# Transformer layer: causal attention, layer norms and a gated multi-layer MLP

A Trainium2 kernel in raw Bass, and a series of changes to it. Each change is traced through the code, then its result is given.

The kernel runs a transformer layer over B batches: layer norm, latent attention with a causal mask and a row maximum, a norm and residual add, then an MLP with its own norms and residual add, done in G groups of BANK columns. Each engine has one hand-ordered queue: the tensor engine does matmuls and transposes, the scalar engine exponentials, activations and rounding copies, the vector engine statistics, normalisation and low parts, and Pool the `pow` steps and residual adds. Attention steps are pipelined: while batch b is attended, batch b + 1 is prepared, and `o_sb[p]`, `lat_hh[p]` and similar buffers alternate by parity. The engines are ordered only by counting semaphores such as `o_ready`, `post_ready`, `o_ln_ready` and `both_ready`, whose thresholds are computed from the batch or group number. `x_sb` holds the input and is updated in place by `add_x1` and `add_y` before it is stored.

## The inputs

The reference program's inputs, by name, type and shape:

~~~text
L0_attn_hidden_states: float32 [8, 1024, 128]
L0_attn_W_basis: float32 [64, 128]
L0_attn_W_v: float32 [128, 128]
L0_attn_b_v: float32 [128]
L0_attn_W_o: float32 [128, 128]
L0_attn_b_o: float32 [128]
L0_ffn_w1_w: float32 [512, 128]
L0_ffn_w1_s: float32 [512]
L0_ffn_w2_w: float32 [512, 128]
L0_ffn_w2_s: float32 [512]
L0_ffn_h1_w: float32 [512, 512]
L0_ffn_h1_s: float32 [512]
L0_ffn_h2_w: float32 [512, 512]
L0_ffn_h2_s: float32 [512]
L0_ffn_w3_w: float32 [128, 512]
L0_ffn_w3_s: float32 [128]
~~~

## The kernel

This version passes the check below. Parts that the changes do not touch are left out, as marked.

~~~python
from contextlib import ExitStack
import concourse.bass as bass
from concourse import mybir
F32 = mybir.dt.float32
F32R = mybir.dt.float32r
BF16 = mybir.dt.bfloat16
I32 = mybir.dt.int32
U32 = mybir.dt.uint32
ALU = mybir.AluOpType
ACT = mybir.ActivationFunctionType
AX_X = mybir.AxisListType.X
P = 128
BANK = 512
EPS = 1e-5
NEG = -3.0e38
def layer_kernel(nc, x, w_basis_dup_t, w_v, w_o_t, b_v, b_o, w_mlp_t, s_mlp, s_down, out):
    T = x.shape[1]
    B = x.shape[0]
    C = x.shape[2]
    R = w_basis_dup_t.shape[1] // 2
    HID = w_mlp_t.shape[1]
    KC = HID // P
    NT = T // P
    HALVES = T // BANK
    G = B * T // BANK
    GT = BANK // P
    SCALE = float(R) ** -0.5
# ... lines 28 to 30 left out
    NCH = len(chunks)
# ... lines 32 to 36 left out
    NMX = len(max_chunks)
    W1, W2, WH1, WH2, W3 = 0, 1, 2, 2 + KC, 2 + 2 * KC
    WK = W3 + 1
    W_STEP = 3
    w_late = range(W_STEP * (B // 2 - 1), WK)
    assert w_mlp_t.shape[0] == WK * P and KC * C == HID
    with ExitStack() as ctx:
        def sb(name, shape, dt=F32, scope=ctx):
            return scope.enter_context(nc.sbuf_tensor(name, shape, dt))
        def sem(name):
            return ctx.enter_context(nc.semaphore(name))
# ... lines 48 to 109 left out
        with ExitStack() as one:
            ps = lambda name, shape: one.enter_context(nc.psum_tensor(name, shape, F32))
# ... lines 112 to 115 left out
        with ExitStack() as two:
            ps = lambda name, shape: two.enter_context(nc.psum_tensor(name, shape, F32))
# ... lines 118 to 127 left out
        out_stored = sem("out_stored")
        setup_pe = sem("setup_pe")
        setup_dve = sem("setup_dve")
        pool_step = sem("pool_step")
        w_hi_ready = sem("w_hi_ready")
        w_lo_ready = sem("w_lo_ready")
        flag_step = sem("flag_step")
        ln1_step = sem("ln1_step")
        ln1_var = sem("ln1_var")
        ln1_rstd = sem("ln1_rstd")
        ln1_ready = sem("ln1_ready")
        xn_ready = sem("xn_ready")
        xn_dve_ready = sem("xn_dve_ready")
        t_done = sem("t_done")
        xt_ready = sem("xt_ready")
        lat_done = sem("lat_done")
        hi_ready = sem("hi_ready")
        hm_ready = sem("hm_ready")
        lo_ready = sem("lo_ready")
        val_done = sem("val_done")
        val_ready = sem("val_ready")
        max_scores_done = sem("max_scores_done")
        max_ready = sem("max_ready")
        max_joined = sem("max_joined")
        max_row_done = sem("max_row_done")
# ... lines 153 to 158 left out
        post_var = sem("post_var")
        post_ready = sem("post_ready")
        o_ln_ready = sem("o_ln_ready")
        x1_ready = sem("x1_ready")
        both_step = sem("both_step")
# ... lines 164 to 189 left out
            def __init__(self, eng, semaphore, base):
                self.eng, self.sem, self.value = eng, semaphore, base
            def then(self, ins):
                ins.then_inc(self.sem, 1)
                self.value = self.value + 1
                self.eng.wait_ge(self.sem, self.value)
# ... lines 196 to 205 left out
        AGGREGATE_STEPS = 2
        x_cols, y_cols = slice(0, GT), slice(GT, 2 * GT)
        LN1_STEPS = 2 + AGGREGATE_STEPS
        POST_STEPS = 1 + AGGREGATE_STEPS + 1
        BOTH_STEPS = 1 + AGGREGATE_STEPS
        block = ctx.enter_context(nc.Block())
        @block.sync
        def _(sp):
            xr = x.rearrange("b (t p) c -> b p t c", p=P)
            def load_x(b, b_dram):
                sp.dma_start(x_sb[:, bass.ts(b, NT), :], xr[b_dram]).then_inc(x_loaded, 16)
            load_x(0, 0)
            for dst, src in ((w_basis[:], w_basis_dup_t), (w_v_sb[:], w_v), (w_o_sb[:], w_o_t),
                             (b_v_col[:], b_v), (b_o_bc[:], b_o.to_broadcast([P, C]))):
                sp.dma_start(dst, src).then_inc(w_attn_loaded, 16)
            for b in range(1, B):
                sp.wait_ge(x_loaded, 16 * b)
                load_x(b, b)
                if b == 2:
                    sp.dma_start(w_raw[:], w_mlp_t.rearrange("(k p) n -> p k n", p=P)).then_inc(w_mlp_loaded, 16)
            sp.dma_start(scales[:], s_mlp).then_inc(s_loaded, 16)
            sp.dma_start(s_down_col[:], s_down).then_inc(s_loaded, 16)
            outr = out.rearrange("b (h t p) c -> (b h) p t c", p=P, t=GT)
            with sp.Fori(0, G) as g:
                sp.wait_ge(out_ready, g + 1)
                sp.dma_start(outr[bass.ds(g, 1)].rearrange("g p t c -> (g p) t c"),
                             x_sb[:, bass.ts(g, GT), :]).then_inc(out_stored, 16)
            sp.wait_ge(out_stored, 16 * G)
        @block.gpsimd
        def _(pool):
# ... lines 236 to 251 left out
            def copy_hm(b, p):
                for h in range(HALVES):
                    s = slice(h * BANK, (h + 1) * BANK)
                    pool.wait_ge(hi_ready, HALVES * b + h + 1)
                    pool.tensor_tensor(lat_hm[p][0:R, s], lat_hh[p][0:R, s].bitcast(F32),
                                       ones[0:R, 0:1].to_broadcast([R, BANK]),
                                       ALU.mult).then_inc(hm_ready, 1)
            def rstd1(b):
                pool.wait_ge(ln1_var, b + 1)
                pool.tensor_tensor(ln_rstd[:], ln_var[:], minus_half[:], ALU.pow).then_inc(ln1_rstd, 1)
            def rstd_post(b):
                pool.wait_ge(post_var, b + 1)
                pool.tensor_tensor(post_rstd[:], post_v[:], minus_half[:], ALU.pow).then_inc(post_ready, 1)
            def add_x1(b):
                pool.wait_ge(o_ln_ready, b + 1)
                xs = x_sb[:, bass.ts(b, NT), :]
                pool.tensor_tensor(xs, xs, o_ln[:], ALU.add).then_inc(x1_ready, 1)
            def rstd_both(n, cols=slice(None)):
                pool.wait_ge(both_var, n + 1)
                pool.tensor_tensor(ln_rstd[:, cols], ln_var[:, cols], minus_half[:, cols],
                                   ALU.pow).then_inc(both_ready, 1)
            def lo_weights(k):
                pool.wait_ge(w_hi_ready, k + 1)
                w = bass.ds(k, 1)
                pool.tensor_tensor(w_lo[:, w], w_raw[:, w], w_hi[:, w].bitcast(F32),
                                   ALU.subtract).then_inc(w_lo_ready, 1)
# ... lines 278 to 280 left out
            copy_hm(0, 0)
            def step(b, p, weights=(), first=False, last=False):
                if not first:
                    rstd_post(b - 1)
                copy_hm(b + 1, 1 - p)
                for k in weights:
                    lo_weights(k)
                if last:
                    rstd_both(0)
                else:
                    rstd1(b + 2)
                if not first:
                    add_x1(b - 1)
            step(0, 0, [0, 1], first=True)
            step(1, 1, [2])
            with pool.Fori(1, B // 2 - 1) as i:
                step(2 * i, 0, [W_STEP * i, W_STEP * i + 1])
                step(2 * i + 1, 1, [W_STEP * i + 2])
            step(B - 2, 0, w_late, last=True)
            rstd_post(B - 2)
            add_x1(B - 2)
            def add_y(g):
                pool.wait_ge(y_ln_ready, g + 1)
                xs = x_sb[:, bass.ts(g, GT), :]
                pool.tensor_tensor(xs, xs, y_ln[:], ALU.add).then_inc(out_ready, 1)
            rstd_both(1, x_cols)
            rstd_post(B - 1)
            rstd_both(2, x_cols)
            add_x1(B - 1)
            with pool.Fori(2, G - 2) as g:
                rstd_both(g + 1)
                add_y(g - 2)
            for g in range(G - 2, G + 2):
                rstd_both(g + 1, y_cols)
                add_y(g - 2)
        @block.scalar
        def _(act):
            def normalise(b, h, halves=1):
                if h == 0:
                    act.wait_ge(ln1_ready, b + 1)
                for t in half_tiles[h]:
                    ins = act.activation(xn[:, t, :], x_sb[:, bass.ds(b * NT + t, 1), :],
                                         ACT.Identity, bias=ln_bias[:, t:t + 1], scale=ln_rstd[:, t:t + 1])
                ins.then_inc(xn_ready, halves)
            def copy_xt(b):
                for h in range(HALVES):
                    act.wait_ge(t_done, HALVES * b + h + 1)
                    act.copy(xt[:, h * BANK:(h + 1) * BANK], ps_prep[:, h, :]).then_inc(xt_ready, 1)
            def round_lat(b, p, h):
                act.wait_ge(lat_done, HALVES * b + h + 1)
                act.copy(lat_hh[p][:, h * BANK:(h + 1) * BANK], ps_prep[:, h, :]).then_inc(hi_ready, 1)
            def exp(b, j):
                for n, (jj, q, width) in enumerate(chunks):
                    if jj == j:
                        act.wait_ge(scores_done, NCH * b + n + 1)
                        at = probs_at[j] + q - j * P
                        act.activation(probs[:, at:at + width], ps_s[:, n % 2, 0:width], ACT.Exp,
                                       scale=SCALE).then_inc(probs_ready, 1)
            def copy_o(b, p, t):
                act.wait_ge(o_done, NT * b + t + 1)
                act.copy(o_sb[p][:, t, :], ps_o[:, t % 2, 0:C + 1]).then_inc(o_ready, 1)
            def copy_max_row(b, p, bank):
                for h in range(HALVES):
                    act.wait_ge(max_row_done, HALVES * b + h + 1)
                    act.mul(lat_hm[p][R:R + 1, h * BANK:(h + 1) * BANK], bank[R:R + 1, h, :],
                            -1.0).then_inc(max_row_ready, 1)
            def hi_weights(k):
                act.wait_ge(w_mlp_loaded, 16)
                w = bass.ds(k, 1)
                act.copy(w_hi[:, w], w_raw[:, w]).then_inc(w_hi_ready, 1)
            def round_xt(g):
                act.wait_ge(t2_done, g + 1)
                act.copy(xt_hi[:, 0, :], ps_t[:].rearrange("p t c -> p (t c)")).then_inc(xt2_hi_ready, 1)
            def step(b, p, first=False, prep=True, norm=True, weights=()):
                if prep and not first:
                    copy_xt(b + 1)
                exp(b, 0)
                if prep and not first:
                    round_lat(b + 1, 1 - p, 0)
                exp(b, 1)
                if prep and not first:
                    round_lat(b + 1, 1 - p, 1)
                exp(b, 2)
                copy_o(b, p, 0)
                exp(b, 3)
                copy_o(b, p, 1)
                if not prep:
                    round_xt(0)
                for k in weights:
                    hi_weights(k)
                copy_o(b, p, 2)
                exp(b, 4)
                copy_o(b, p, 3)
                exp(b, 5)
                if norm:
                    normalise(b + 2, 0)
                copy_o(b, p, 4)
                exp(b, 6)
                if norm:
                    normalise(b + 2, 1)
                if prep:
                    copy_o(b, p, 5)
                exp(b, 7)
                if prep:
                    copy_o(b, p, 6)
                    copy_max_row(b + 1, 1 - p, ps_prep)
                    copy_o(b, p, 7)
            normalise(0, 0, HALVES)
            copy_xt(0)
            round_lat(0, 0, 0)
            round_lat(0, 0, 1)
            normalise(1, 0)
            normalise(1, 1)
            copy_xt(1)
            round_lat(1, 1, 0)
            round_lat(1, 1, 1)
            copy_max_row(0, 0, ps_o)
            step(0, 0, first=True, weights=[0, 1])
            step(1, 1, weights=[2])
            with act.Fori(1, B // 2 - 1) as i:
                step(2 * i, 0, weights=[W_STEP * i, W_STEP * i + 1])
                step(2 * i + 1, 1, weights=[W_STEP * i + 2])
            step(B - 2, 0, norm=False, weights=w_late)
            step(B - 1, 1, prep=False, norm=False)
            def silu(g, c):
                act.wait_ge(g_done, KC * g + c + 1)
                act.activation(gate[:, c % 2, :], ps_g[:, c % 2, :], ACT.Silu,
                               scale=scales[:, 0, c:c + 1]).then_inc(gate_ready, 1)
            def hi_h1(g, c):
                act.wait_ge(gated, KC * g + c + 1)
                act.copy(h1_hi[:, c, :], h1_full[:, c, :]).then_inc(h1_hi_ready, 1)
            def gelu2(g, c):
                act.wait_ge(h2_done, KC * g + c + 1)
                if c >= 2:
                    act.wait_ge(h2_ready, KC * g + c - 1)
                act.activation(h2_full[:, c % 2, :], ps_h[:, c % 2, :], ACT.Gelu,
                               scale=scales[:, 2, c:c + 1]).then_inc(h2_act, 1)
            def hi_h2(g, c):
                act.wait_ge(h2_act, KC * g + c + 1)
                act.copy(h2_hi[:, c, :], h2_full[:, c % 2, :]).then_inc(h2_hi_ready, 1)
            def gelu3(g, c):
                act.wait_ge(h3_done, KC * g + c + 1)
                if c >= 2:
                    act.wait_ge(h3_ready, KC * g + c - 1)
                act.activation(h3_full[:, c % 2, :], ps_h[:, c % 2, :], ACT.Gelu,
                               scale=scales[:, 3, c:c + 1]).then_inc(h3_act, 1)
            def hi_h3(g, c):
                act.wait_ge(h3_act, KC * g + c + 1)
                act.copy(h3_hi[:, c, :], h3_full[:, c % 2, :]).then_inc(h3_hi_ready, 1)
            def scale_y(g):
                act.wait_ge(y_done, g + 1)
                act.activation(yt[:], ps_y[:].rearrange("p t n -> p (t n)"), ACT.Copy,
                               scale=s_down_col[:, 0:1]).then_inc(yt_ready, 1)
            def mlp_step(g, has_t=True, has_3=True, has_y=True, last_o=False):
                silu(g, 0)
                silu(g, 1)
                if last_o:
                    copy_o(B - 1, 1, NT - 3)
                if has_3:
                    hi_h2(g - 1, KC - 1)
                if has_y:
                    scale_y(g - 2)
                hi_h1(g, 0)
                silu(g, 2)
                hi_h1(g, 1)
                silu(g, 3)
                hi_h1(g, 2)
                if last_o:
                    copy_o(B - 1, 1, NT - 2)
                if has_3:
                    gelu3(g - 1, 0)
                hi_h1(g, 3)
                if last_o:
                    copy_o(B - 1, 1, NT - 1)
                if has_3:
                    gelu3(g - 1, 1)
                    hi_h3(g - 1, 0)
                if has_t:
                    round_xt(g + 1)
                if has_3:
                    hi_h3(g - 1, 1)
                    for c in range(2, KC):
                        gelu3(g - 1, c)
                        hi_h3(g - 1, c)
                for c in range(KC):
                    gelu2(g, c)
                    if c < KC - 1:
                        hi_h2(g, c)
            act.wait_ge(s_loaded, 32)
            mlp_step(0, has_3=False, has_y=False, last_o=True)
            mlp_step(1, has_y=False)
            with act.Fori(2, G - 1) as g:
# ... lines 473 to 481 left out
        def _(v):
# ... lines 483 to 489 left out
            def ln1_stats(b, half):
                if half == 0:
                    v.wait_ge(x_loaded, 16 * (b + 1))
                for t in half_tiles[half]:
                    ins = v.bn_stats(bn[:, t, :], x_sb[:, bass.ds(b * NT + t, 1), :])
                ins.then_inc(ln1_step, 1)
            def ln1_variance(b):
                v.wait_ge(ln1_step, LN1_STEPS * b + 2)
                aggregate(v, Steps(v, ln1_step, LN1_STEPS * b + 2), bn[:], ln_mean[:], ln_var[:],
                          ln_t[:], EPS).then_inc(ln1_var, 1)
            def ln1_scale(b):
                v.wait_ge(ln1_rstd, b + 1)
                v.scalar_tensor_tensor(out=ln_bias[:], in0=ln_mean[:], scalar=-1.0, in1=ln_rstd[:],
                                       op0=ALU.mult, op1=ALU.mult).then_inc(ln1_ready, 1)
            def lo_lat(b, p):
                for h in range(HALVES):
                    s = slice(h * BANK, (h + 1) * BANK)
                    v.wait_ge(hi_ready, HALVES * b + h + 1)
                    v.tensor_copy(lat_hl[p][0:R, s], lat_hh[p][0:R, s])
                    v.tensor_tensor(lat_hl[p][R:P, s], ps_prep[R:P, h, :],
                                    lat_hh[p][R:P, s].bitcast(F32), ALU.subtract)
                    v.tensor_tensor(lat_l1[p][0:R, s], ps_prep[0:R, h, :],
                                    lat_hh[p][0:R, s].bitcast(F32), ALU.subtract).then_inc(lo_ready, 1)
            def bias_values(b, p, h):
                v.wait_ge(val_done, HALVES * b + h + 1)
                n = BANK // P
                v.tensor_tensor(values[p][:, h * n:(h + 1) * n, 0:C],
                                ps_prep[:, h, :].rearrange("p (t c) -> p t c", c=C),
                                b_vo_bc[:].unsqueeze(1).to_broadcast([P, n, C]),
                                ALU.add).then_inc(val_ready, 1)
            def take_max(b, n):
                t, k, width = max_chunks[n]
                v.wait_ge(max_scores_done, NMX * b + n + 1)
                v.reduce_max(row_max[:, k // BANK, t:t + 1], ps_max[:, n % 2, 0:width],
                             AX_X).then_inc(max_ready, 1)
            def join_max(b):
                v.wait_ge(max_ready, NMX * (b + 1))
                two = slice(BANK // P, NT)
                v.tensor_tensor(row_max[:, 0, two], row_max[:, 0, two], row_max[:, 1, two],
                                ALU.max).then_inc(max_joined, 1)
            def post_stats(b, p, tiles):
                for t in tiles:
                    v.wait_ge(o_ready, NT * b + t + 1)
                    ins = v.bn_stats(post_bn[:, t, :], o_sb[p][:, t, 0:C])
                return ins
            def post_variance(b, p, ins):
                st = Steps(v, post_step, POST_STEPS * b)
                st.then(ins)
                r = o_sb[p][:, :, C]
                v.scalar_tensor_tensor(out=post_r2[:], in0=r, scalar=EPS, in1=r,
                                       op0=ALU.mult, op1=ALU.mult)
                st.then(aggregate(v, st, post_bn[:], post_mean[:], post_v[:], post_t[:], 0.0))
                v.tensor_tensor(post_v[:], post_v[:], post_r2[:], ALU.add).then_inc(post_var, 1)
            def post_normalise(b, p, tiles):
                for t in tiles:
                    ins = v.tensor_scalar(o_ln[:, t, :], o_sb[p][:, t, 0:C], post_mean[:, t:t + 1],
                                          post_rstd[:, t:t + 1], ALU.subtract, ALU.mult)
                if tiles[-1] == NT - 1:
                    ins.then_inc(o_ln_ready, 1)
            def prep_step(b, p, first=False, last=False):
                if last:
                    stats = (x1_stats(0, 0), x1_stats(1, GT))[1]
                else:
                    ln1_stats(b + 2, 0)
                    ln1_stats(b + 2, 1)
                if not first:
                    post_variance(b - 1, 1 - p, post_stats(b - 1, 1 - p, range(NT - 2, NT)))
                lo_lat(b + 1, 1 - p)
                take_max(b + 1, 0)
                take_max(b + 1, 1)
                bias_values(b + 1, 1 - p, 0)
                bias_values(b + 1, 1 - p, 1)
                take_max(b + 1, 2)
                take_max(b + 1, 3)
                if last:
                    both_variance(0, stats)
                else:
                    ln1_variance(b + 2)
                take_max(b + 1, 4)
                if not first:
                    v.wait_ge(post_ready, b)
                    post_normalise(b - 1, 1 - p, half_tiles[0])
                take_max(b + 1, 5)
                if not last:
                    ln1_scale(b + 2)
                take_max(b + 1, 6)
                post_stats(b, p, range(0, 3))
                for n in range(7, 10):
                    take_max(b + 1, n)
                post_stats(b, p, range(3, 5))
                for n in range(10, NMX):
                    take_max(b + 1, n)
                join_max(b + 1)
                if not first:
                    post_normalise(b - 1, 1 - p, half_tiles[1])
                post_stats(b, p, range(5, NT - 2))
            def x1_stats(g, first):
                for t in range(GT):
                    ins = v.bn_stats(bn[:, first + t, :], x_sb[:, bass.ds(g * GT + t, 1), :])
                return ins
            def both_variance(n, ins, cols=slice(None)):
                st = Steps(v, both_step, BOTH_STEPS * n)
                st.then(ins)
                aggregate(v, st, bn[:, cols], ln_mean[:, cols], ln_var[:, cols], ln_t[:, cols],
                          EPS).then_inc(both_var, 1)
            def normalise_x1(g, first=0):
                for t in range(GT):
# ... lines 597 to 601 left out
            def lo_xt(g):
                v.wait_ge(xt2_hi_ready, g + 1)
                v.tensor_tensor(xt_lo[:, 0, :], ps_t[:].rearrange("p t c -> p (t c)"),
                                xt_hi[:, 0, :].bitcast(F32), ALU.subtract).then_inc(xt2_ready, 1)
            def gate_h1(g, c):
                v.wait_ge(gate_ready, KC * g + c + 1)
                v.wait_ge(u_done, KC * g + c + 1)
                v.scalar_tensor_tensor(out=h1_full[:, c, :], in0=ps_u[:, c % 2, :],
                                       scalar=scales[:, 1, c:c + 1], in1=gate[:, c % 2, :],
                                       op0=ALU.mult, op1=ALU.mult).then_inc(gated, 1)
            def lo_h1(g, c):
                v.wait_ge(h1_hi_ready, KC * g + c + 1)
                v.tensor_tensor(h1_lo[:, c, :], h1_full[:, c, :], h1_hi[:, c, :].bitcast(F32),
                                ALU.subtract).then_inc(h1_ready, 1)
            def lo_h2(g, c):
                v.wait_ge(h2_hi_ready, KC * g + c + 1)
                v.tensor_tensor(h2_lo[:, c, :], h2_full[:, c % 2, :], h2_hi[:, c, :].bitcast(F32),
                                ALU.subtract).then_inc(h2_ready, 1)
            def lo_h3(g, c):
                v.wait_ge(h3_hi_ready, KC * g + c + 1)
                v.tensor_tensor(h3_lo[:, c, :], h3_full[:, c % 2, :], h3_hi[:, c, :].bitcast(F32),
                                ALU.subtract).then_inc(h3_ready, 1)
            def y_stats(g):
                v.wait_ge(y_back, g + 1)
                for t in range(GT):
                    ins = v.bn_stats(bn[:, GT + t, :], ps_y[:, t, :])
                return ins
            def normalise_y(g, first=False):
                if not first:
                    v.wait_ge(out_ready, g)
                for t in range(GT):
                    a = GT + t
                    ins = v.tensor_scalar(y_ln[:, t, :], ps_y[:, t, :], ln_mean[:, a:a + 1],
                                          ln_rstd[:, a:a + 1], ALU.subtract, ALU.mult)
                ins.then_inc(y_ln_ready, 1)
            def mlp_step(g, has_x=True, has_t=True, has_3=True, has_y=True, first_y=False,
                         wait_x1=False, post=()):
                gate_h1(g, 0)
                gate_h1(g, 1)
                if has_3:
                    lo_h2(g - 1, KC - 1)
                lo_h1(g, 0)
                gate_h1(g, 2)
                lo_h1(g, 1)
                gate_h1(g, 3)
                if has_3 and has_x:
                    if wait_x1:
                        v.wait_ge(x1_ready, B)
                    ins = x1_stats(g + 2, 0)
                lo_h1(g, 2)
                if has_y:
                    ins = y_stats(g - 2)
                if not has_3:
                    lo_h1(g, 3)
                    ins = x1_stats(g + 2, 0)
                cols = slice(None) if has_x and has_y else x_cols if has_x else y_cols
                both_variance(g + 1, ins, cols)
                if has_3:
                    lo_h1(g, 3)
                    lo_h3(g - 1, 0)
                if has_t:
                    lo_xt(g + 1)
                if has_3:
                    lo_h3(g - 1, 1)
                v.wait_ge(both_ready, g + 2)
                if has_y:
                    normalise_y(g - 2, first_y)
                if has_3:
                    lo_h3(g - 1, 2)
                if has_x:
                    normalise_x1(g + 2)
                if has_3:
                    lo_h3(g - 1, 3)
                for c in range(KC - 1):
                    lo_h2(g, c)
                    if c < len(post):
                        post[c]()
            ln1_stats(0, 0)
            ln1_stats(0, 1)
            ln1_variance(0)
            setup()
            ln1_scale(0)
            for t in half_tiles[1]:
                ins = v.tensor_scalar(xn[:, t, :], x_sb[:, t, :], ln_mean[:, t:t + 1],
                                      ln_rstd[:, t:t + 1], ALU.subtract, ALU.mult)
            ins.then_inc(xn_dve_ready, 1)
            v.wait_ge(xn_ready, HALVES)
            ln1_stats(1, 0)
            ln1_stats(1, 1)
            ln1_variance(1)
            lo_lat(0, 0)
            for n in range(NMX):
                take_max(0, n)
                if n == 0:
                    ln1_scale(1)
                if n == 3:
                    bias_values(0, 0, 0)
                if n == 4:
                    bias_values(0, 0, 1)
            join_max(0)
            prep_step(0, 0, first=True)
            prep_step(1, 1)
            with v.Fori(1, B // 2 - 1) as i:
                for p in range(2):
                    prep_step(2 * i + p, p)
            prep_step(B - 2, 0, last=True)
            post_variance(B - 2, 0, post_stats(B - 2, 0, range(NT - 2, NT)))
            v.wait_ge(both_ready, 1)
            normalise_x1(0, 0)
            v.wait_ge(w_lo_ready, WK)
            v.tensor_reduce(lo_max[:], w_lo[:].rearrange("p k n -> p (k n)").bitcast(U32),
                            AX_X, ALU.max).then_inc(flag_step, 1)
            v.wait_ge(flag_step, 2)
            v.tensor_scalar(lo_flag[:], ps_prep[0:1, 1, 0:1], 0.0, None,
                            ALU.is_gt).then_inc(flag_step, 1)
            lo_xt(0)
            normalise_x1(1, GT)
            v.wait_ge(post_ready, B - 1)
            post_normalise(B - 2, 0, range(NT))
            v.wait_ge(s_loaded, 32)
            last = B - 1
            mlp_step(0, has_3=False, has_y=False,
                     post=[lambda: post_stats(last, 1, half_tiles[0]),
                           lambda: post_variance(last, 1, post_stats(last, 1, half_tiles[1]))])
            v.wait_ge(post_ready, B)
            mlp_step(1, has_y=False, post=[lambda: post_normalise(last, 1, half_tiles[0]),
                                           lambda: post_normalise(last, 1, half_tiles[1])])
            mlp_step(2, first_y=True, wait_x1=True)
            with v.Fori(3, G - 2) as g:
                mlp_step(g)
            mlp_step(G - 2, has_x=False)
            mlp_step(G - 1, has_x=False, has_t=False)
            lo_h2(G - 1, KC - 1)
            both_variance(G + 1, y_stats(G - 2), y_cols)
            lo_h3(G - 1, 0)
            lo_h3(G - 1, 1)
            v.wait_ge(both_ready, G + 2)
            normalise_y(G - 2)
            lo_h3(G - 1, 2)
# ... lines 741 to 745 left out
        def _(pe):
            pe.wait_ge(consts_ready, 1)
            pe.wait_ge(w_attn_loaded, 80)
            pe.matmul(ps_prep[:, 0, 0:P], w_v_sb[:], w_o_sb[:], start=True, stop=True).then_inc(setup_pe, 1)
            pe.wait_ge(setup_dve, 1)
            pe.matmul(ps_prep[:, 1, 0:P], b_v_bc[:], w_o_sb[:], start=True, stop=True).then_inc(setup_pe, 1)
            pe.wait_ge(setup_dve, 3)
            def transpose_x(b, h):
                pe.wait_ge(xn_ready, HALVES * b + h + 1)
                for t in half_tiles[h]:
                    c = t * P - h * BANK
                    ins = pe.transpose(ps_prep[:, h, c:c + P], xn[:, t, :], ident[:])
                ins.then_inc(t_done, 1)
            def latents(b, h):
                pe.wait_ge(xt_ready, HALVES * b + h + 1)
                pe.matmul(ps_prep[:, h, :], w_basis[:], xt[:, h * BANK:(h + 1) * BANK],
                          start=True, stop=True).then_inc(lat_done, 1)
            def make_values(b, h):
                pe.wait_ge(lo_ready, HALVES * b + h + 1)
                for t in half_tiles[h]:
                    c = t * P - h * BANK
                    ins = pe.matmul(ps_prep[:, h, c:c + P], xt[:, t * P:(t + 1) * P], w_vo[:],
                                    start=True, stop=True)
                ins.then_inc(val_done, 1)
            def max_scores(b, p, n):
                t, k, width = max_chunks[n]
                if n == 0:
                    pe.wait_ge(hi_ready, HALVES * (b + 1))
                    pe.wait_ge(lo_ready, HALVES * b + 1)
                if n == 1:
                    pe.wait_ge(lo_ready, HALVES * (b + 1))
                if n >= 2:
                    pe.wait_ge(max_ready, NMX * b + n - 1)
                end = (t + 1) * P
                own = k + width == end
                ins = pe.matmul(ps_max[:, n % 2, 0:width], lat_hh[p][:, t * P:end],
                                lat_hl[p][:, k:k + width], start=True, stop=not own)
                if own:
                    ins = pe.matmul(ps_max[:, n % 2, width - P:width], ident_bf[:], mask_q[:],
                                    start=False, stop=True)
                ins.then_inc(max_scores_done, 1)
            def lay_max(b, bank):
                pe.wait_ge(max_joined, b + 1)
                pe.wait_ge(val_ready, HALVES * (b + 1))
                for t in range(NT):
                    h, c = divmod(t * P, BANK)
                    ins = pe.matmul(bank[R:R + 1, h, c:c + P], row_max[:, 0, t:t + 1], ident[:],
                                    start=True, stop=True)
                    if c + P == BANK:
                        ins.then_inc(max_row_done, 1)
            def scores(b, p, j):
                if j == 0:
                    pe.wait_ge(max_row_ready, HALVES * (b + 1))
                    pe.wait_ge(hm_ready, HALVES * (b + 1))
                for n, (jj, q, width) in enumerate(chunks):
                    if jj != j:
                        continue
                    if n >= 2:
                        pe.wait_ge(probs_ready, NCH * b + n - 1)
                    own = q == j * P
                    k = slice(j * P, (j + 1) * P)
                    pe.matmul(ps_s[:, n % 2, 0:width], lat_hh[p][:, k], lat_hl[p][:, q:q + width],
                              start=True, stop=False)
                    ins = pe.matmul(ps_s[:, n % 2, 0:width], lat_l1[p][:, k], lat_hm[p][:, q:q + width],
                                    start=False, stop=not own)
                    if own:
                        ins = pe.matmul(ps_s[:, n % 2, 0:P], ident_bf[:], mask_k[:], start=False, stop=True)
                    ins.then_inc(scores_done, 1)
            def attend(b, p, t):
                pe.wait_ge(probs_ready, NCH * b + chunks_to[t])
                if t >= 2:
                    pe.wait_ge(o_ready, NT * b + t - 1)
                for j in range(t + 1):
                    at = probs_at[j] + (t - j) * P
                    ins = pe.matmul(ps_o[:, t % 2, 0:C + 1], probs[:, at:at + P], values[p][:, j, :],
                                    start=(j == 0), stop=(j == t))
                ins.then_inc(o_done, 1)
            def prep_step(b, p, first=False):
                def maxima(*ns):
                    for n in ns:
                        max_scores(b + 1, 1 - p, n)
                if not first:
                    pe.wait_ge(max_row_ready, HALVES * (b + 1))
                    transpose_x(b + 1, 0)
                    transpose_x(b + 1, 1)
                scores(b, p, 0)
                if not first:
                    latents(b + 1, 0)
                scores(b, p, 1)
                if not first:
                    latents(b + 1, 1)
                scores(b, p, 2)
                attend(b, p, 0)
                attend(b, p, 1)
                scores(b, p, 3)
                attend(b, p, 2)
                maxima(0, 1)
                make_values(b + 1, 0)
                make_values(b + 1, 1)
                maxima(2, 3)
                scores(b, p, 4)
                attend(b, p, 3)
                maxima(4, 5)
                attend(b, p, 4)
                scores(b, p, 5)
                maxima(6)
                scores(b, p, 6)
                maxima(7, 8)
                attend(b, p, 5)
                maxima(9, 10)
                attend(b, p, 6)
                maxima(11)
                scores(b, p, 7)
                lay_max(b + 1, ps_prep)
                attend(b, p, 7)
            transpose_x(0, 0)
            pe.wait_ge(xn_dve_ready, 1)
            transpose_x(0, 1)
            latents(0, 0)
            latents(0, 1)
            for n in range(NMX):
                max_scores(0, 0, n)
                if n == 3:
                    make_values(0, 0)
                if n == 4:
                    make_values(0, 1)
                if 6 <= n < 8:
                    pe.wait_ge(val_ready, n - 5)
                    transpose_x(1, n - 6)
                if 8 <= n < 10:
                    latents(1, n - 8)
            lay_max(0, ps_o)
            prep_step(0, 0, first=True)
            prep_step(1, 1)
            with pe.Fori(1, B // 2 - 1) as i:
# ... lines 881 to 883 left out
            def transpose_x1(g):
                pe.wait_ge(xn2_ready, g + 1)
                for t in range(GT):
                    ins = pe.transpose(ps_t[:, t, :], xn2[:, t, :], ident[:])
                ins.then_inc(t2_done, 1)
            last = B - 1
            scores(last, 1, 0)
            scores(last, 1, 1)
            for t in range(NT - 3):
                attend(last, 1, t)
                scores(last, 1, t + 2)
                if t == 1:
                    transpose_x1(0)
                if t == NT - 4:
                    pe.wait_ge(flag_step, 1)
                    pe.matmul(ps_prep[0:1, 1, 0:1], lo_max[:], ones[:, 0:1], start=True,
                              stop=True).then_inc(flag_step, 1)
            scores(last, 1, NT - 1)
            pe.wait_ge(flag_step, 3)
            any_lo = pe.value_load(lo_flag[0:1, 0:1], min_val=0, max_val=1)
            def product(bank, weights, hi, lo, general, ready=None, before=0):
                for k, (chunk, cols) in enumerate(weights):
                    if ready is not None:
                        pe.wait_ge(ready, before + k + 1)
                    passes = [(w_hi, hi), (w_hi, lo)] + ([(w_lo, hi)] if general else [])
                    for n, (w, h) in enumerate(passes):
                        ins = pe.matmul(bank, w[:, chunk, cols], h[:, k, :], start=(k == 0 and n == 0),
                                        stop=(k == len(weights) - 1 and n == len(passes) - 1))
                return ins
            def columns(c):
                return slice(c * P, (c + 1) * P)
            def up(g, c, general):
# ... lines 916 to 920 left out
                product(ps_u[:, c % 2, :], [(W2, columns(c))], xt_hi, xt_lo, general).then_inc(u_done, 1)
            def hidden2(g, general, first=False):
                pe.wait_ge(h1_ready, KC * (g + 1))
                for c in range(KC):
                    if first and c < 2:
                        pe.wait_ge(o_ready, NT * B - 1 + c)
                    if c >= 2:
                        pe.wait_ge(h2_act, KC * g + c - 1)
                    elif not first:
                        pe.wait_ge(h3_act, KC * g + c - 1)
                    product(ps_h[:, c % 2, :], [(WH1 + k, columns(c)) for k in range(KC)], h1_hi, h1_lo,
                            general).then_inc(h2_done, 1)
            def hidden3(g, c, general):
# ... lines 934 to 937 left out
                product(ps_h[:, c % 2, :], [(WH2 + k, columns(c)) for k in range(KC)], h2_hi, h2_lo,
                        general).then_inc(h3_done, 1)
            def down(g, general, first=False):
                if not first:
                    pe.wait_ge(y_ln_ready, g)
                product(ps_y[:].rearrange("p t n -> p (t n)"), [(W3, columns(k)) for k in range(KC)],
                        h3_hi, h3_lo, general, h3_ready, KC * g).then_inc(y_done, 1)
            def transpose_y(g):
                pe.wait_ge(yt_ready, g + 1)
                for t in range(GT):
                    ins = pe.transpose(ps_y[:, t, :], yt[:, t * P:(t + 1) * P], ident[:])
                ins.then_inc(y_back, 1)
            def mlp_step(g, general, has_t=True, has_3=True, has_y=True, first=False):
                if first:
                    pe.wait_ge(probs_ready, NCH * B)
                up(g, 0, general)
                up(g, 1, general)
                if first:
                    attend(last, 1, NT - 3)
                if has_t:
                    transpose_x1(g + 1)
                up(g, 2, general)
                up(g, 3, general)
                if first:
                    attend(last, 1, NT - 2)
                    attend(last, 1, NT - 1)
                if has_y:
                    transpose_y(g - 2)
                if has_3:
                    for c in range(KC):
                        hidden3(g - 1, c, general)
                hidden2(g, general, first)
                if has_3:
                    down(g - 1, general, not has_y)
# ... lines 972 to 987 left out
def kernel(**inputs):
# ... lines 989 to 992 left out
    def a(name):
        return np.asarray(inputs[name])
# ... lines 995 to 1010 left out
    for name, value in in_map.items():
        value = np.ascontiguousarray(value)
        arrays[name + "_dram"] = value
        args.append(nc.dram_tensor(name + "_dram", value.shape, mb.dt.from_np(value.dtype),
                                   kind="ExternalInput").ap())
    x = in_map["x"]
    args.append(nc.dram_tensor("out_dram", x.shape, mb.dt.from_np(x.dtype), kind="ExternalOutput").ap())
# ... lines 1018 to 1021 left out
~~~

## The check

Each version is built for the chip and then run in the instruction-level simulator with its race detector on. The run must end, and the outputs must be finite and agree with the reference within bounds. A version can fail by a data race (a PSUM bank conflict among them), a semaphore race, a deadlock, NaN or inf, wrong values, a read of memory that it has not written, or a refusal by the build. The simulator fills memory that was never written with NaN and refuses most reads of bytes that still belong to an earlier tile.

## Change 1, to the kernel above

~~~diff
--- before.py
+++ after.py
@@ -305,8 +305,8 @@
                 pool.tensor_tensor(xs, xs, y_ln[:], ALU.add).then_inc(out_ready, 1)
             rstd_both(1, x_cols)
             rstd_post(B - 1)
+            add_x1(B - 1)
             rstd_both(2, x_cols)
-            add_x1(B - 1)
             with pool.Fori(2, G - 2) as g:
                 rstd_both(g + 1)
                 add_y(g - 2)
@@ -351,7 +351,7 @@
             def round_xt(g):
                 act.wait_ge(t2_done, g + 1)
                 act.copy(xt_hi[:, 0, :], ps_t[:].rearrange("p t c -> p (t c)")).then_inc(xt2_hi_ready, 1)
-            def step(b, p, first=False, prep=True, norm=True, weights=()):
+            def step(b, p, first=False, reuse=True, prep=True, norm=True, weights=()):
                 if prep and not first:
                     copy_xt(b + 1)
                 exp(b, 0)
@@ -361,6 +361,8 @@
                 if prep and not first:
                     round_lat(b + 1, 1 - p, 1)
                 exp(b, 2)
+                if reuse:
+                    act.wait_ge(o_ln_ready, b - 1)
                 copy_o(b, p, 0)
                 exp(b, 3)
                 copy_o(b, p, 1)
@@ -395,8 +397,8 @@
             round_lat(1, 1, 0)
             round_lat(1, 1, 1)
             copy_max_row(0, 0, ps_o)
-            step(0, 0, first=True, weights=[0, 1])
-            step(1, 1, weights=[2])
+            step(0, 0, first=True, reuse=False, weights=[0, 1])
+            step(1, 1, reuse=False, weights=[2])
             with act.Fori(1, B // 2 - 1) as i:
                 step(2 * i, 0, weights=[W_STEP * i, W_STEP * i + 1])
                 step(2 * i + 1, 1, weights=[W_STEP * i + 2])
@@ -566,13 +568,10 @@
                 else:
                     ln1_variance(b + 2)
                 take_max(b + 1, 4)
-                if not first:
-                    v.wait_ge(post_ready, b)
-                    post_normalise(b - 1, 1 - p, half_tiles[0])
                 take_max(b + 1, 5)
+                take_max(b + 1, 6)
                 if not last:
                     ln1_scale(b + 2)
-                take_max(b + 1, 6)
                 post_stats(b, p, range(0, 3))
                 for n in range(7, 10):
                     take_max(b + 1, n)
@@ -581,7 +580,8 @@
                     take_max(b + 1, n)
                 join_max(b + 1)
                 if not first:
-                    post_normalise(b - 1, 1 - p, half_tiles[1])
+                    v.wait_ge(post_ready, b)
+                    post_normalise(b - 1, 1 - p, range(NT))
                 post_stats(b, p, range(5, NT - 2))
             def x1_stats(g, first):
                 for t in range(GT):
@@ -847,10 +847,11 @@
                 attend(b, p, 3)
                 maxima(4, 5)
                 attend(b, p, 4)
+                maxima(6)
                 scores(b, p, 5)
-                maxima(6)
+                maxima(7)
                 scores(b, p, 6)
-                maxima(7, 8)
+                maxima(8)
                 attend(b, p, 5)
                 maxima(9, 10)
                 attend(b, p, 6)
~~~

The change delays and merges `post_normalise` in the vector `prep_step`, adds an `o_ln_ready` wait before `copy_o`, shifts some `maxima`, and puts `add_x1(B - 1)` ahead of `rstd_both(2, x_cols)`. Two things are to be checked: whether `o_sb[p]` is fully read before `copy_o` rewrites it, and whether the `o_ln_ready` count `add_x1(B - 1)` awaits can arrive without `rstd_both(2, x_cols)` having run.

In `step(b, p)` the scalar queue's `copy_o(b, p, 0)` rewrites `o_sb[p]`, which last held batch b - 2. The last reader of that batch is its `post_normalise`, called in vector `prep_step(b - 1)`. `ins.then_inc(o_ln_ready, 1)` fires once per batch, so `act.wait_ge(o_ln_ready, b - 1)` counts batches 0 to b - 2. The buffer has been read; steps 0 and 1, with `reuse=False`, rewrite nothing.

The `prep_step` calls supply B - 2 counts of `o_ln_ready`, and `post_normalise(B - 2, 0, range(NT))` makes B - 1. The count B comes from the second `post` entry of vector `mlp_step(1, ...)`, in its closing `for c in range(KC - 1)` loop. Ahead of that loop stands `v.wait_ge(both_ready, g + 2)`, which asks for 3. `rstd_both(0)` and `rstd_both(1, x_cols)` supply 2.

The third count is `rstd_both(2, x_cols)`, now queued behind `add_x1(B - 1)`, which waits for `o_ln_ready` at B. Pool sees B - 1 and waits for the vector engine; the vector engine sees 2 and waits for Pool. Neither queue can move.

Verdict: it deadlocks.

Result: the version deadlocked.

~~~text
DeadlockException: Deadlock detected!
simulate(): machine quiescent with 17 timeline(s) still parked — deadlock:
  Core 0: PL waits for DVE, DVE waits for PL.
  The program has branches, so an instruction said to be still to come may never run.
  Core 0: PL is stuck at I-297 (TensorTensor, kernel.py:268): o_ln_ready (Sem138) is 7 and must be >= 8. DVE I-2264 (TensorScalarPtr, kernel.py:547) would add 1, but comes 16 instructions after I-2245, where DVE is stuck.
  Core 0: DVE is stuck at I-2245 (EventSemaphore, just before kernel.py:622): both_ready (Sem1
~~~

## Change 2, to the kernel above

~~~diff
--- before.py
+++ after.py
@@ -137,7 +137,6 @@
         ln1_rstd = sem("ln1_rstd")
         ln1_ready = sem("ln1_ready")
         xn_ready = sem("xn_ready")
-        xn_dve_ready = sem("xn_dve_ready")
         t_done = sem("t_done")
         xt_ready = sem("xt_ready")
         lat_done = sem("lat_done")
@@ -305,8 +304,8 @@
                 pool.tensor_tensor(xs, xs, y_ln[:], ALU.add).then_inc(out_ready, 1)
             rstd_both(1, x_cols)
             rstd_post(B - 1)
+            add_x1(B - 1)
             rstd_both(2, x_cols)
-            add_x1(B - 1)
             with pool.Fori(2, G - 2) as g:
                 rstd_both(g + 1)
                 add_y(g - 2)
@@ -315,13 +314,13 @@
                 add_y(g - 2)
         @block.scalar
         def _(act):
-            def normalise(b, h, halves=1):
+            def normalise(b, h):
                 if h == 0:
                     act.wait_ge(ln1_ready, b + 1)
                 for t in half_tiles[h]:
                     ins = act.activation(xn[:, t, :], x_sb[:, bass.ds(b * NT + t, 1), :],
                                          ACT.Identity, bias=ln_bias[:, t:t + 1], scale=ln_rstd[:, t:t + 1])
-                ins.then_inc(xn_ready, halves)
+                ins.then_inc(xn_ready, 1)
             def copy_xt(b):
                 for h in range(HALVES):
                     act.wait_ge(t_done, HALVES * b + h + 1)
@@ -385,7 +384,7 @@
                     copy_o(b, p, 6)
                     copy_max_row(b + 1, 1 - p, ps_prep)
                     copy_o(b, p, 7)
-            normalise(0, 0, HALVES)
+            normalise(0, 0)
             copy_xt(0)
             round_lat(0, 0, 0)
             round_lat(0, 0, 1)
@@ -635,7 +634,7 @@
                                           ln_rstd[:, a:a + 1], ALU.subtract, ALU.mult)
                 ins.then_inc(y_ln_ready, 1)
             def mlp_step(g, has_x=True, has_t=True, has_3=True, has_y=True, first_y=False,
-                         wait_x1=False, post=()):
+                         last_post=False, wait_x1=False):
                 gate_h1(g, 0)
                 gate_h1(g, 1)
                 if has_3:
@@ -661,6 +660,8 @@
                     lo_h3(g - 1, 0)
                 if has_t:
                     lo_xt(g + 1)
+                if last_post:
+                    post_variance(B - 1, 1, post_stats(B - 1, 1, range(NT)))
                 if has_3:
                     lo_h3(g - 1, 1)
                 v.wait_ge(both_ready, g + 2)
@@ -674,8 +675,10 @@
                     lo_h3(g - 1, 3)
                 for c in range(KC - 1):
                     lo_h2(g, c)
-                    if c < len(post):
-                        post[c]()
+                    if last_post and c < 2:
+                        if c == 0:
+                            v.wait_ge(post_ready, B)
+                        post_normalise(B - 1, 1, half_tiles[c])
             ln1_stats(0, 0)
             ln1_stats(0, 1)
             ln1_variance(0)
@@ -684,7 +687,7 @@
             for t in half_tiles[1]:
                 ins = v.tensor_scalar(xn[:, t, :], x_sb[:, t, :], ln_mean[:, t:t + 1],
                                       ln_rstd[:, t:t + 1], ALU.subtract, ALU.mult)
-            ins.then_inc(xn_dve_ready, 1)
+            ins.then_inc(xn_ready, 1)
             v.wait_ge(xn_ready, HALVES)
             ln1_stats(1, 0)
             ln1_stats(1, 1)
@@ -719,13 +722,8 @@
             v.wait_ge(post_ready, B - 1)
             post_normalise(B - 2, 0, range(NT))
             v.wait_ge(s_loaded, 32)
-            last = B - 1
-            mlp_step(0, has_3=False, has_y=False,
-                     post=[lambda: post_stats(last, 1, half_tiles[0]),
-                           lambda: post_variance(last, 1, post_stats(last, 1, half_tiles[1]))])
-            v.wait_ge(post_ready, B)
-            mlp_step(1, has_y=False, post=[lambda: post_normalise(last, 1, half_tiles[0]),
-                                           lambda: post_normalise(last, 1, half_tiles[1])])
+            mlp_step(0, has_3=False, has_y=False, last_post=True)
+            mlp_step(1, has_y=False)
             mlp_step(2, first_y=True, wait_x1=True)
             with v.Fori(3, G - 2) as g:
                 mlp_step(g)
@@ -770,9 +768,6 @@
             def max_scores(b, p, n):
                 t, k, width = max_chunks[n]
                 if n == 0:
-                    pe.wait_ge(hi_ready, HALVES * (b + 1))
-                    pe.wait_ge(lo_ready, HALVES * b + 1)
-                if n == 1:
                     pe.wait_ge(lo_ready, HALVES * (b + 1))
                 if n >= 2:
                     pe.wait_ge(max_ready, NMX * b + n - 1)
@@ -844,22 +839,23 @@
                 make_values(b + 1, 1)
                 maxima(2, 3)
                 scores(b, p, 4)
+                maxima(4)
                 attend(b, p, 3)
-                maxima(4, 5)
-                attend(b, p, 4)
+                maxima(5)
                 scores(b, p, 5)
                 maxima(6)
+                attend(b, p, 4)
+                maxima(7)
                 scores(b, p, 6)
-                maxima(7, 8)
+                maxima(8)
                 attend(b, p, 5)
                 maxima(9, 10)
+                scores(b, p, 7)
+                maxima(11)
                 attend(b, p, 6)
-                maxima(11)
-                scores(b, p, 7)
                 lay_max(b + 1, ps_prep)
                 attend(b, p, 7)
             transpose_x(0, 0)
-            pe.wait_ge(xn_dve_ready, 1)
             transpose_x(0, 1)
             latents(0, 0)
             latents(0, 1)
~~~

The change folds `xn_dve_ready` into `xn_ready`, moves the last batch's post-normalisation into vector `mlp_step(0)`, runs `add_x1(B - 1)` before `rstd_both(2, x_cols)`, and reorders `prep_step` on the tensor engine. Two things are to be checked: whether `add_x1(B - 1)` gets its `o_ln_ready` count without needing `rstd_both(2, x_cols)`, and whether each `xn_ready` threshold in `transpose_x` implies that its own half of `xn` is written.

Vector `mlp_step(0, has_3=False, has_y=False, last_post=True)` runs `post_variance(B - 1, ...)` after `lo_xt(1)` and calls `post_normalise(B - 1, 1, half_tiles[c])` for c of 0 and 1, which raises `o_ln_ready` to B. The only `both_ready` wait in that step asks for 2, supplied by `rstd_both(0)` and `rstd_both(1, x_cols)`, both ahead of `add_x1(B - 1)` on Pool. The count of 3 is first asked for in `mlp_step(1)`, so this place holds.

For batch 0, `xn` has two writers. The scalar engine's `normalise(0, 0)` writes `half_tiles[0]`; the vector loop of `v.tensor_scalar` writes `half_tiles[1]`. Each now adds 1 to `xn_ready`. The scalar work is released by `ln1_scale(0)`, which directly precedes the vector loop, so the two run side by side with no order between them.

`transpose_x(0, 0)` waits for `xn_ready` at 1 and reads `half_tiles[0]`. If the vector loop finishes first, that 1 stands for the other half, and the transposes read tiles the scalar engine has yet to write. The threshold of 2 implies both halves; the threshold of 1 names neither writer, which is a semaphore race and a hazard on the chip as well.

Verdict: it fails with a semaphore race.

Result: the version failed with a semaphore race.

~~~text
SemaphoreRace: PE (I-2641) waits for semaphore $116 xn_ready >= 1, which can be met by DVE (I-1283) (incremented it to 1) and also by Activation (I-347) (incremented it to 2): on hardware the wait may pass after either.
~~~

## Change 3, to the kernel above

~~~diff
--- before.py
+++ after.py
@@ -351,7 +351,7 @@
             def round_xt(g):
                 act.wait_ge(t2_done, g + 1)
                 act.copy(xt_hi[:, 0, :], ps_t[:].rearrange("p t c -> p (t c)")).then_inc(xt2_hi_ready, 1)
-            def step(b, p, first=False, prep=True, norm=True, weights=()):
+            def step(b, p, first=False, reuse=True, prep=True, norm=True, weights=()):
                 if prep and not first:
                     copy_xt(b + 1)
                 exp(b, 0)
@@ -361,6 +361,8 @@
                 if prep and not first:
                     round_lat(b + 1, 1 - p, 1)
                 exp(b, 2)
+                if reuse:
+                    act.wait_ge(o_ln_ready, b - 1)
                 copy_o(b, p, 0)
                 exp(b, 3)
                 copy_o(b, p, 1)
@@ -395,8 +397,8 @@
             round_lat(1, 1, 0)
             round_lat(1, 1, 1)
             copy_max_row(0, 0, ps_o)
-            step(0, 0, first=True, weights=[0, 1])
-            step(1, 1, weights=[2])
+            step(0, 0, first=True, reuse=False, weights=[0, 1])
+            step(1, 1, reuse=False, weights=[2])
             with act.Fori(1, B // 2 - 1) as i:
                 step(2 * i, 0, weights=[W_STEP * i, W_STEP * i + 1])
                 step(2 * i + 1, 1, weights=[W_STEP * i + 2])
@@ -566,13 +568,10 @@
                 else:
                     ln1_variance(b + 2)
                 take_max(b + 1, 4)
-                if not first:
-                    v.wait_ge(post_ready, b)
-                    post_normalise(b - 1, 1 - p, half_tiles[0])
                 take_max(b + 1, 5)
+                take_max(b + 1, 6)
                 if not last:
                     ln1_scale(b + 2)
-                take_max(b + 1, 6)
                 post_stats(b, p, range(0, 3))
                 for n in range(7, 10):
                     take_max(b + 1, n)
@@ -581,7 +580,8 @@
                     take_max(b + 1, n)
                 join_max(b + 1)
                 if not first:
-                    post_normalise(b - 1, 1 - p, half_tiles[1])
+                    v.wait_ge(post_ready, b)
+                    post_normalise(b - 1, 1 - p, range(NT))
                 post_stats(b, p, range(5, NT - 2))
             def x1_stats(g, first):
                 for t in range(GT):
@@ -770,9 +770,6 @@
             def max_scores(b, p, n):
                 t, k, width = max_chunks[n]
                 if n == 0:
-                    pe.wait_ge(hi_ready, HALVES * (b + 1))
-                    pe.wait_ge(lo_ready, HALVES * b + 1)
-                if n == 1:
                     pe.wait_ge(lo_ready, HALVES * (b + 1))
                 if n >= 2:
                     pe.wait_ge(max_ready, NMX * b + n - 1)
@@ -847,10 +844,11 @@
                 attend(b, p, 3)
                 maxima(4, 5)
                 attend(b, p, 4)
+                maxima(6)
                 scores(b, p, 5)
-                maxima(6)
+                maxima(7)
                 scores(b, p, 6)
-                maxima(7, 8)
+                maxima(8)
                 attend(b, p, 5)
                 maxima(9, 10)
                 attend(b, p, 6)
~~~

The change merges the two `post_normalise` calls of vector `prep_step` after `join_max`, adds an `o_ln_ready` wait before `copy_o`, moves `maxima` calls, and makes the first `max_scores` wait on `lo_ready` alone. Two things are to be checked: whether `o_ln_ready` at `b - 1` means `o_sb[p]` has been fully read, and whether `lo_ready` at `HALVES * (b + 1)` covers both halves of `lat_hh` and `lat_hl`.

`p` alternates, so `copy_o(b, p, 0)` rewrites the `o_sb[p]` of batch b - 2. Its last reader is the merged `post_normalise` over `range(NT)` in vector `prep_step(b - 1)`. That range ends at NT - 1, so each batch raises `o_ln_ready` once, on its last tile, and batch b - 2 brings b - 1. The vector queue is strict FIFO, as the Trainium skill's page "TensorE: Matmul & The Clock Gate" states, so earlier reads precede it. Ahead of that call the vector queue needs, directly or through the tensor queue and Pool, scalar work of steps up to b - 1 and none later, among it `o_ready` of batches up to b - 1, and `hi_ready` of batch b, which `round_lat` raises in step b - 1. So the wait closes no circle. Steps 0 and 1 fill each buffer for the first time.

`max_scores` reads `lat_hh[p]` and `lat_hl[p]`. Pass `h` of `lo_lat(b, p)` waits for `hi_ready` at `HALVES * b + h + 1`, writes both row ranges of `lat_hl[p]`, and raises `lo_ready` on its final subtraction. A count of `HALVES * (b + 1)` therefore means every pass finished, and the last pass had seen every `round_lat` of `lat_hh[p]`. Vector `lo_lat` precedes `take_max(b + 1, 0)` and both `latents` precede `maxima(0, 1)`, so the count arrives.

Verdict: it passes the check.

Result: the version passed the check.

## Change 4, to the kernel above

~~~diff
--- before.py
+++ after.py
@@ -305,8 +305,8 @@
                 pool.tensor_tensor(xs, xs, y_ln[:], ALU.add).then_inc(out_ready, 1)
             rstd_both(1, x_cols)
             rstd_post(B - 1)
+            add_x1(B - 1)
             rstd_both(2, x_cols)
-            add_x1(B - 1)
             with pool.Fori(2, G - 2) as g:
                 rstd_both(g + 1)
                 add_y(g - 2)
@@ -635,7 +635,7 @@
                                           ln_rstd[:, a:a + 1], ALU.subtract, ALU.mult)
                 ins.then_inc(y_ln_ready, 1)
             def mlp_step(g, has_x=True, has_t=True, has_3=True, has_y=True, first_y=False,
-                         wait_x1=False, post=()):
+                         last_post=False, wait_x1=False):
                 gate_h1(g, 0)
                 gate_h1(g, 1)
                 if has_3:
@@ -661,6 +661,8 @@
                     lo_h3(g - 1, 0)
                 if has_t:
                     lo_xt(g + 1)
+                if last_post:
+                    post_variance(B - 1, 1, post_stats(B - 1, 1, range(NT)))
                 if has_3:
                     lo_h3(g - 1, 1)
                 v.wait_ge(both_ready, g + 2)
@@ -674,8 +676,10 @@
                     lo_h3(g - 1, 3)
                 for c in range(KC - 1):
                     lo_h2(g, c)
-                    if c < len(post):
-                        post[c]()
+                    if last_post and c < 2:
+                        if c == 0:
+                            v.wait_ge(post_ready, B)
+                        post_normalise(B - 1, 1, half_tiles[c])
             ln1_stats(0, 0)
             ln1_stats(0, 1)
             ln1_variance(0)
@@ -719,13 +723,8 @@
             v.wait_ge(post_ready, B - 1)
             post_normalise(B - 2, 0, range(NT))
             v.wait_ge(s_loaded, 32)
-            last = B - 1
-            mlp_step(0, has_3=False, has_y=False,
-                     post=[lambda: post_stats(last, 1, half_tiles[0]),
-                           lambda: post_variance(last, 1, post_stats(last, 1, half_tiles[1]))])
-            v.wait_ge(post_ready, B)
-            mlp_step(1, has_y=False, post=[lambda: post_normalise(last, 1, half_tiles[0]),
-                                           lambda: post_normalise(last, 1, half_tiles[1])])
+            mlp_step(0, has_3=False, has_y=False, last_post=True)
+            mlp_step(1, has_y=False)
             mlp_step(2, first_y=True, wait_x1=True)
             with v.Fori(3, G - 2) as g:
                 mlp_step(g)
~~~

The change moves the last batch's `post_normalise` from vector `mlp_step(1)` into `mlp_step(0)` and its `post_stats` and `post_variance` earlier in `mlp_step(0)`, all under `last_post`, and puts `add_x1(B - 1)` ahead of `rstd_both(2, x_cols)`. Two things are to be checked: whether every `o_ready` count `post_stats` awaits can arrive while the vector queue stands there, and whether `o_ln_ready` reaches `B` before the vector queue waits for the result of `rstd_both(2, x_cols)`.

`post_stats(B - 1, 1, range(NT))` waits for `o_ready` up to NT * B. Scalar `step(B - 1, 1, prep=False, norm=False)` copies tiles 0 to 4, and scalar `mlp_step(0, ...)` with `last_o=True` copies NT - 3, NT - 2 and NT - 1, then issues `round_xt(1)`. On the vector queue `lo_xt(1)` stands just ahead of `post_stats` and waits for `xt2_hi_ready` at 2, which is that `round_xt(1)`. The scalar queue is strict FIFO, so all NT copies were issued ahead of it, and no count awaits anything further from the vector engine.

`post_variance` raises `post_var` to B. Pool's earlier `add_x1(B - 2)` has its count from `post_normalise(B - 2, 0, range(NT))`, and `rstd_both(1, x_cols)` has `both_variance(1, ...)`. So `rstd_post(B - 1)` runs and `post_ready` reaches B.

Still in `mlp_step(0)`, the `both_ready` wait asks for 2, supplied by Pool's first two `rstd_both` calls, which stand ahead of `add_x1(B - 1)`. `lo_h2(0, 0)` and `lo_h2(0, 1)` follow, each with one half of `post_normalise`, and `o_ln_ready` reaches B. The wait for 3 stands in `mlp_step(1)`. By then `add_x1(B - 1)` has its count, and `rstd_both(2, x_cols)` follows it.

Verdict: it passes the check.

Result: the version passed the check.

## Change 5, on top of change 4

~~~diff
--- before.py
+++ after.py
@@ -305,8 +305,8 @@
                 pool.tensor_tensor(xs, xs, y_ln[:], ALU.add).then_inc(out_ready, 1)
             rstd_both(1, x_cols)
             rstd_post(B - 1)
+            rstd_both(2, x_cols)
             add_x1(B - 1)
-            rstd_both(2, x_cols)
             with pool.Fori(2, G - 2) as g:
                 rstd_both(g + 1)
                 add_y(g - 2)
@@ -566,13 +566,10 @@
                 else:
                     ln1_variance(b + 2)
                 take_max(b + 1, 4)
-                if not first:
-                    v.wait_ge(post_ready, b)
-                    post_normalise(b - 1, 1 - p, half_tiles[0])
                 take_max(b + 1, 5)
+                take_max(b + 1, 6)
                 if not last:
                     ln1_scale(b + 2)
-                take_max(b + 1, 6)
                 post_stats(b, p, range(0, 3))
                 for n in range(7, 10):
                     take_max(b + 1, n)
@@ -846,10 +843,11 @@
                 attend(b, p, 3)
                 maxima(4, 5)
                 attend(b, p, 4)
+                maxima(6)
                 scores(b, p, 5)
-                maxima(6)
+                maxima(7)
                 scores(b, p, 6)
-                maxima(7, 8)
+                maxima(8)
                 attend(b, p, 5)
                 maxima(9, 10)
                 attend(b, p, 6)
~~~

The change puts `rstd_both(2, x_cols)` back ahead of `add_x1(B - 1)`, removes the `post_ready` wait and the `half_tiles[0]` `post_normalise` from vector `prep_step`, and moves `take_max` and `maxima` calls earlier. Two things are to be checked: whether every tile of `o_ln` is written for each batch before `o_ln_ready` is raised, and whether `post_rstd` is complete before the `post_normalise` in `prep_step` reads it.

`add_x1(b)` on Pool waits for `o_ln_ready` at b + 1 and reads all of `o_ln[:]`. In the version it starts from, `prep_step` wrote batch b - 1 in two calls, `half_tiles[0]` and `half_tiles[1]`. Only the second remains. Its `tiles[-1] == NT - 1` test still raises `o_ln_ready`, so the count no longer covers the first half. `prep_step(1, 1)` raises it to 1 for batch 0, and `add_x1(0)` in Pool's `step(1, 1)` reads the `half_tiles[0]` tiles unwritten. The `range(NT)` call for batch B - 2 stands after every `prep_step`.

`post_rstd` comes from `rstd_post(b - 1)`, ahead of `rstd1(b + 2)` on Pool. `ln1_scale(b + 2)` still waits for that later result before the remaining `post_normalise`. Each Pool core finishes its share of one instruction before the next, per the Trainium skill's page "GPSIMD Engine Reference", so ordinary steps are covered. `prep_step(B - 2, 0, last=True)` skips `ln1_scale`, leaving its read of `post_rstd` unordered: a second fault.

That fault lies in the last `prep_step`. `add_x1(0)` comes first, and reads memory that nothing has written.

Verdict: it reads memory that it has not written, or goes out of bounds.

Result: the version read memory that it had not written, or went out of bounds.

~~~text
RuntimeError: Attempt to read data for sbuf tensor o_ln (id: 33) accessed memory that's partially uninitialized
~~~
